# A change to a kernel

A Trainium2 kernel in raw Bass. Each change is traced through the code before it is run; then its result is given, and at the end why.

## The inputs

The reference program's inputs, by name, type and shape:

~~~text
x: float32 [625, 512]
src: int32 [20625]
dst: int32 [20625]
edge_type_2: int32 [20625]
L0_gnn_basis1: float32 [30, 512, 512]
L0_gnn_att1: float32 [2, 30]
L0_gnn_gate_w1: float32 [2, 512, 1]
L0_gnn_root1: float32 [512, 512]
L0_gnn_bias1: float32 [512]
L0_gnn_basis2: float32 [30, 512, 512]
L0_gnn_att2: float32 [2, 30]
L0_gnn_gate_w2: float32 [2, 512, 1]
L0_gnn_root2: float32 [512, 512]
L0_gnn_bias2: float32 [512]
L0_mix_W_qkv: float32 [512, 1536]
L0_mix_W_out: float32 [512, 512]
L0_mix_b_out: float32 [512]
L0_ffn_Wr: float32 [512, 8]
L0_ffn_br: float32 [8]
L0_ffn_W1: float32 [8, 512, 512]
L0_ffn_b1: float32 [8, 512]
L0_ffn_W2: float32 [8, 512, 512]
L0_ffn_b2: float32 [8, 512]
L1_gnn_W1: float32 [512, 128]
L1_gnn_b1: float32 [128]
L1_gnn_a1s: float32 [128]
L1_gnn_a1d: float32 [128]
L1_gnn_Wsk1: float32 [512, 128]
L1_gnn_bsk1: float32 [128]
L1_gnn_g1: float32 [128]
L1_gnn_be1: float32 [128]
L1_gnn_Wh1: float32 [16, 128, 512]
L1_gnn_bh1: float32 [16, 512]
L1_gnn_Wh2: float32 [16, 512, 128]
L1_gnn_bh2: float32 [16, 128]
L1_gnn_Wsk2: float32 [128, 1024]
L1_gnn_bsk2: float32 [1024]
L1_gnn_W2: float32 [128, 1024]
L1_gnn_b2: float32 [1024]
L1_gnn_a2s: float32 [1024]
L1_gnn_a2d: float32 [1024]
L1_gnn_g2: float32 [1024]
L1_gnn_be2: float32 [1024]
L1_gnn_Wsk3: float32 [1024, 512]
L1_gnn_bsk3: float32 [512]
L1_gnn_W3: float32 [1024, 512]
L1_gnn_b3: float32 [512]
L1_gnn_a3s: float32 [512]
L1_gnn_a3d: float32 [512]
L1_gnn_g3: float32 [512]
L1_gnn_be3: float32 [512]
L1_mix_Wq: float32 [512, 512]
L1_mix_Wkv: float32 [1024, 512]
L1_ffn_Wg: float32 [512, 8]
L1_ffn_W1: float32 [8, 512, 128]
L1_ffn_b1: float32 [8, 128]
L1_ffn_W2: float32 [8, 128, 512]
L1_ffn_b2: float32 [8, 512]
~~~

## The kernel

This version passes the check below. Parts that the changes do not touch are left out, as marked.

~~~python
from contextlib import ExitStack
import concourse.bass as bass
from concourse import mybir
ALU = mybir.AluOpType
ACT = mybir.ActivationFunctionType
AX_X = mybir.AxisListType.X
F32 = mybir.dt.float32
FR = mybir.dt.float32r
F16 = mybir.dt.float16
I32 = mybir.dt.int32
U32 = mybir.dt.uint32
P = 125
NT = 5
N = 625
ET = 165
SEGS = [(t, min(t + n, 165)) for k in range(0, 165, 22) for t, n in ((k, 8), (k + 8, 8), (k + 16, 6)) if t < 165]
KEY = 5760.0
# ... lines 18 to 63 left out
def build(nc, A, out):
    ctx = ExitStack()
    with ctx:
        def sb(name, shape, dt=F32):
# ... lines 68 to 72 left out
        D0 = sb("D0", [128, NT, N])
# ... lines 74 to 77 left out
        twos = sb("twos", [8, 128])
        zer = sb("zer", [128, 512], F16)
# ... lines 80 to 96 left out
        bh1 = sb("bh1", [128, 16, 4])
        bh2 = sb("bh2", [128, 16])
# ... lines 99 to 111 left out
        def fr(name, off, *dims, p=128):
            return nc.alloc_sbuf_tensor_at(name, [p, *dims], FR, offset=arena + 4 * off)
        def f32(v):
            return v.bitcast(F32)
        def ar(off, *dims, p=128):
            n = 1
            for d in dims:
                n *= d
            v = AR[0:p, off:off + n]
            if len(dims) == 1:
                return v
            names = "abcdefgh"[:len(dims)]
            return v.rearrange("p (%s) -> p %s" % (" ".join(names), " ".join(names)),
                               **{k: d for k, d in zip(names, dims)})
        oXN, oXT, oG, oZ, oW1, oW2, oR2, oRING, oA, oOT, oR1, oWO, oB = (
            0, 2560, 5120, 10240, 15440, 19536, 23632, 25680, 31824, 33872, 36400, 38448, 40496)
        s_pe, s_v, s_s, s_g = sem("s_pe"), sem("s_v"), sem("s_s"), sem("s_g")
        T, V, S, G = Queue(s_pe), Queue(s_v), Queue(s_s), Queue(s_g)
# ... lines 130 to 132 left out
        def load(name, dst, src, *after):
            s = sem("d_" + name)
            def go(d=dst, r=src, s=s):
                ye.dma_start(d, r).then_inc(s, 16)
            Y(go, *after, inc=False)
            all_loads.append((s, 16))
            return (s, 16)
        slot_free = [[], [], [], []]
        slot_at = [0]
        def take():
            i = slot_at[0]
            slot_at[0] = (i + 1) % 4
            return i
        def sl(i, a, b, p=128):
            return PS[0:p, i * 1024 + a:i * 1024 + b]
        def mm(o, l, r, start, stop, *after, inc=False):
            return T(lambda: te.matmul(o, l, r, start=start, stop=stop), *after, inc=inc)
        def chain(o, pairs, *after):
            n = len(pairs)
            for i, pr in enumerate(pairs):
                t = mm(o, pr[0], pr[1], i == 0, i == n - 1, *(after if i == 0 else ()), *pr[2:], inc=(i == n - 1))
            return t
        def wide(i, pairs, *after):
            for a, b in WIDE:
                t = chain(sl(i, a, b), [(pr[0], pr[1][:, a:b], *pr[2:]) for pr in pairs], *after)
            return t
        def ts(o, i, s1, s2, op0, op1=None, *after, q=None):
            q = q or V
            e = ge if q is G else ve
            if op1 is None:
                return q(lambda: e.tensor_scalar(o, i, s1, None, op0), *after)
            return q(lambda: e.tensor_scalar(o, i, s1, s2, op0, op1), *after)
        def tt(o, a, b, op, *after, q=None):
            q = q or V
            e = ge if q is G else ve
            return q(lambda: e.tensor_tensor(o, a, b, op), *after)
# ... lines 169 to 173 left out
        def vcopy(o, i, *after):
            return V(lambda: ve.tensor_copy(o, i), *after)
        def act(o, i, f, *after, bias=0.0, scale=1.0):
            if f == ACT.Copy:
                return S(lambda: se.activation(o, i, f, scale=scale), *after)
            return S(lambda: se.activation(o, i, f, bias=bias, scale=scale), *after)
# ... lines 180 to 212 left out
        for _ in range(3):
# ... lines 214 to 227 left out
        t_bh1 = load("bh1", bh1[:, :, :], A["bh1"])
        t_bh2 = load("bh2", bh2[:, :], A["bh2"])
        t_eb1 = load("eb1", eb1[:, :], A["eb1"])
        t_ones = G(lambda: ge.memset(ones[:, :], 1.0))
        t_nm = G(lambda: ge.memset(nmagic[:, :], -MAGIC))
        t_eps = G(lambda: ge.memset(eps[:, :], 1e-5))
        t_twos = G(lambda: ge.memset(twos[:, :], 2.0))
        t_zer = G(lambda: ge.memset(zer[:, :], 0.0))
        Am = ar(oA, 2, 4, 16, 16, p=120) if False else AR[0:120, oA:oA + 2048].rearrange(
            "p (v m t) -> p v m t", v=16, m=8)
        t_am0 = G(lambda: ge.memset(AR[0:120, oA:oA + 2048], 0.0))
        def ln_stats(src, F, c, *after):
            n = max(1, F // 512)
            w = min(F, 512)
            for j in range(n):
                t = V(lambda c=c, j=j: ve.bn_stats(st[0:P, c, 6 * j:6 * j + 6], src[0:P, c, j * w:(j + 1) * w]),
                      *(after if j == 0 else ()))
            t = V(lambda c=c: ve.bn_aggr(mv[0:P, c, :], st[0:P, c, 0:6 * n]), t)
            return act(sd[0:P, c:c + 1], mv[0:P, c, 1:2], ACT.Sqrt, t, t_eps, bias=eps[0:P, :])
        def ln_scale(src, dst, c, t):
            t = V(lambda c=c: ve.reciprocal(rs[0:P, c:c + 1], sd[0:P, c:c + 1]), t)
            return ts(dst[0:P, c, :], src[0:P, c, :], mv[0:P, c, 0:1], rs[0:P, c:c + 1], ALU.subtract, ALU.mult, t)
# ... lines 250 to 258 left out
        def ln_affine_lrelu(y, F, g, be, c, *after):
            t = ln_stats(y, F, c, *after)
            t = V(lambda c=c: ve.reciprocal(rs[0:P, c:c + 1], sd[0:P, c:c + 1]), t)
            v = y[0:P, c, :]
            t = stt(v, v, mv[0:P, c, 0:1], g[0][0:P, :], ALU.subtract, ALU.mult, t, g[1])
            t = stt(v, v, rs[0:P, c:c + 1], be[0][0:P, :], ALU.mult, ALU.add, t, be[1])
            return stt(v, v, 0.2, v, ALU.mult, ALU.max, t)
        def transposes(src, c, nk, dstT, *after, k0=0):
            i = take()
# ... lines 268 to 275 left out
        XN = ar(oXN, NT, 512)
        XT = ar(oXT, 4, N)
        def gates(lay, c, t_in):
            i = take()
            t = chain(sl(i, 0, 2, P), [(XT[:, k, c * P:(c + 1) * P], gw[:, lay, k, :]) for k in range(4)],
                      t_in, t_gw, *slot_free[i])
            t = act(gate[0:P, c, :], sl(i, 0, 2, P), ACT.Sigmoid, t)
# ... lines 283 to 285 left out
        t_xt = [transposes(XN, c, 4, XT, t_xn[c]) for c in range(NT)]
        t_gate = [gates(0, c, t_xt[c]) for c in range(NT)]
        base = sc[0:120, 0:2, 0:4]
        def build_A(lay, *after):
            for r in range(2):
                t = ts(sm[0:120, r, 0, 0:4], dmask[0:120, r, :], att[0:120, lay, r:r + 1], None, ALU.mult, None,
                       t_att, t_dm, *after)
            for v in range(16):
                t2 = vcopy(Am[:, v, :, v].rearrange("p (r j) -> p r j", r=2),
# ... lines 295 to 311 left out
        def combo_out(l, tg, o, t, *after):
            h = tg % 2
            a = act(W[l][64 * h:64 * h + 64, 0, tg // 2, :], o[0:64, :], ACT.Copy, t, *after)
            b = act(W[l][64 * h:64 * h + 64, 1, tg // 2, :], o[64:128, :], ACT.Copy, t, *after)
# ... lines 316 to 318 left out
        for k, t in enumerate((t_src, t_dst)):
            t_e.append(vcopy(ef[:, k, :], ei[:, k, :], t))
        tw = ts(ef[:, 2, :], ei[:, 2, :], 0.0, KEY - 1.0, ALU.not_equal, ALU.mult, t_typ)
        tw = ts(ef[:, 2, :], ef[:, 2, :], 1.0, None, ALU.add, None, tw)
        t_e.append(tw)
        NS = len(SEGS)
        ge_ = ar(oOT + 512, NT + 1, ET, p=P)
        ind = ar(oOT + 1536, NT, ET, p=P)
        for b in range(NT + 1):
            tw = ts(ge_[:, b, :], ef[:, 1, :], float(P * b), None, ALU.is_ge, None, *t_e)
        tw = tt(ind, ge_[:, 0:NT, :], ge_[:, 1:NT + 1, :], ALU.subtract, tw)
        cs0, cs1 = take(), take()
        for i, b0, b1 in ((cs0, 0, 3), (cs1, 3, 5)):
            tw2 = T(lambda i=i, b0=b0, b1=b1: te.matmul(
                sl(i, 0, (b1 - b0) * ET, 1), ones[0:P, 0:1], ind[:, b0:b1, :].rearrange("p b t -> p (b t)"),
                start=True, stop=True), tw, t_ones, *slot_free[i])
        fl = flags[0:1, :, :]
        for i, b0, b1 in ((cs0, 0, 3), (cs1, 3, 5)):
            for g, (u, v) in enumerate(SEGS):
                tf_ = V(lambda i=i, b0=b0, b1=b1, g=g, u=u, v=v: ve.tensor_reduce(
                    flags[0:1, g, b0:b1], sl(i, 0, (b1 - b0) * ET, 1).rearrange("p (b t) -> p b t", t=ET)[:, :, u:v],
                    AX_X, ALU.add), tw2)
        t_fl = vcopy(iflags[0:1, :, :], fl, tf_)
        slot_free[cs0] = slot_free[cs1] = [t_fl]
        oh = [(oG if k < 8 else oG + 5120) + 640 * (k % 8) for k in range(16)]
        km = ar(oOT, NT, N, p=P)
        kk = ar(oOT + 3136, NT, N, p=P)
# ... lines 346 to 349 left out
        d0_tok = [None] * NT
        d1_tok = [None] * NT
        seg_done = [[], []]
        def units(n):
            for _ in range(n):
# ... lines 355 to 364 left out
        def one_hots(g):
            u, v = SEGS[g]
            r = []
            for t in range(u, v):
                o = oh[g % 2 * 8 + t - u]
                ts(ar(o, 320, p=P).bitcast(F16)[:, 0:N], iota[0:P, :], ef[:, 0, t:t + 1], ef[:, 2, t:t + 1],
                   ALU.is_equal, ALU.mult, t_io, *t_e, *seg_done[g % 2])
                x = ts(ar(o + 320, 320, p=P).bitcast(F16)[:, 0:N], iota[0:P, :], ef[:, 1, t:t + 1], None, ALU.is_equal)
# ... lines 373 to 376 left out
        for g, (u, v) in enumerate(SEGS):
            first, last = g % 3 == 0, g % 3 == 2 or g == NS - 1
            for b in range(NT):
                T(lambda b=b, g=g: te.reg_load(regs[b], iflags[0:1, g, b:b + 1]), t_fl, inc=False)
            if first:
                for k in range(7):
                    T(lambda k=k: te.matmul(PS[0:P, k * 512:(k + 1) * 512], zer[0:P, 0:P], zer[0:P, :],
                                            start=True, stop=False, skip_group_check=True),
                      t_zer, *t_flush, inc=False)
# ... lines 386 to 396 left out
            x = T(lambda: te.matmul(PS[0:P, 0:512], zer[0:P, 0:P], zer[0:P, :], start=False, stop=True,
                                    skip_group_check=True))
            seg_done[g % 2] = [x]
            if last:
                units(2)
                t_flush, kt = [], []
                for b in range(NT):
                    kt.append(ts(km[:, b, :], PS[0:P, b * N:(b + 1) * N], 1.0 / KEY, MAGIC, ALU.mult, ALU.add, x, t_fl,
                                 *([d0_tok[b], d1_tok[b]] if g > 2 else [])))
                for b in range(NT):
                    k = km[:, b, :]
                    a = act(k, k, ACT.Identity, kt[b], t_nm, bias=nmagic[0:P, :])
                    o = D0[0:P, b, :] if g <= 2 else kk[:, b, :]
                    c = stt(o, k, -KEY, PS[0:P, b * N:(b + 1) * N], ALU.mult, ALU.add, a)
                    t_flush.append(c)
                    if g <= 2:
# ... lines 413 to 419 stand in the diff
            units(14 if last else 0 if first else 16)
        units(256)
        t_cb2 = unit[1][0]
        t_cbs = unit[1]
        t_D = [d0_tok, d1_tok]
        for i in range(4):
            slot_free[i] = list(t_flush) + list(t_cbs)
        t_adj_end = list(t_flush) + list(d0_tok) + list(d1_tok) + list(t_cbs)
        Wqkv = ar(oRING, 4, 1536)
        t_wqkv = load("wqkv", Wqkv, A["L0_mix_W_qkv"].rearrange("(k p) n -> p k n", p=128), *ring_done)
        R1 = ar(oR2, 4, 512)
        t_r1 = load("r1", R1, A["L0_gnn_root1"].rearrange("(k p) n -> p k n", p=128))
        def phi(o, i, tmpb, t, *after):
            a = ts(tmpb, i, 0.0, None, ALU.min, None, t, *after)
            b = act(tmpb, tmpb, ACT.Exp, a)
            return stt(o, i, 0.0, tmpb, ALU.max, ALU.add, b)
        def mix(got, Wq, Wk, Wv, vscale, oq, ot, okv, okr, t_w, t_in, *after):
            qT = ar(oq, 4, N)
            tb = [ar(ot + 625 * i, 625) for i in range(2)]
            KV = ar(okv, 4, 128)
            KS = ar(okv + 512, 4, 128)
            kr = ar(okr, NT, 512)
            vr = ar(okr + 2560, NT, 4, 130)
            tz = G(lambda: ge.memset(KV, 0.0), *after)
            t1 = G(lambda: ge.memset(vr[0:P, :, :, 128:129], 1.0), *after)
            tq, tkv = [], []
            tfree = [[], []]
            for m in range(4):
                i = take()
                t = wide(i, [(Wq[:, k, m * 128:(m + 1) * 128], XT[:, k, :]) for k in range(4)], t_w, *t_in, *slot_free[i])
# ... lines 450 to 454 left out
            for c in range(NT):
                i = take()
                for j, Wx in enumerate((Wk, Wv)):
                    t = chain(sl(i, 512 * j, 512 * j + 512, P), [(XT[:, k, c * P:(c + 1) * P], Wx(k)) for k in range(4)],
                              *slot_free[i])
                b = act(vr[0:P, c, :, 0:128], sl(i, 512, 1024, P).rearrange("p (m e) -> p m e", m=4), ACT.Copy, t, *after,
# ... lines 461 to 464 left out
                tkv += [a, b]
                yield
            tb_ = []
            for m in range(4):
                if m % 2 == 0:
                    i = take()
                o = sl(i, m % 2 * 512, m % 2 * 512 + 129)
                t = chain(o, [(kr[0:P, c, m * 128:(m + 1) * 128], vr[0:P, c, m, 0:129]) for c in range(NT)],
                          t1, *tkv, *slot_free[i])
                a = vcopy(KV[0:64, m, 0:64], o[0:64, 0:64], t, tz)
                b = vcopy(KV[64:128, m, 64:128], o[64:128, 64:128], t, tz)
                d = ts(KS[:, m, :], bmask[:, :], o[:, 128:129], None, ALU.mult, None, t, t_bm)
# ... lines 477 to 481 left out
        GX = ar(oG, 2, NT, 8, 4, 16)
        ZT = ar(oZ, 2, 4, N)
        def gx_rows(src, c, t_g, *after):
            r_ = []
            for r in range(2):
                o = GX[0:P, r, c, :, :, :].rearrange("p v j t -> p j v t")
                i = src[0:P, c, :].rearrange("p (j v t) -> p j v t", j=4, v=8)
                if r:
                    r_.append(S(lambda c=c, o=o, i=i: se.activation(o, i, ACT.Copy, scale=gate[0:P, c, 1:2]), t_g, *after))
                else:
                    r_.append(ts(o, i, gate[0:P, c, 0:1], None, ALU.mult, None, t_g, *after))
            return r_
        def z_mul(t_gx, *after):
            D = (D0, D1)
            tz = []
            for r in range(2):
                for kc in range(4):
                    i = take()
                    gxv = GX[0:P, r, :, 2 * kc:2 * kc + 2, :, :].rearrange("p c v j t -> p c (v j t)")
                    t = wide(i, [(gxv[:, d, :], D[r][0:P, d, :]) for d in range(NT)],
# ... lines 502 to 511 left out
        for _ in mix(got, Wqkv[:, :, 0:512], lambda k: Wqkv[:, k, 512:1024], lambda k: Wqkv[:, k, 1024:1536], 1.0,
                     oOT, oOT + 2500, oA, 5060, t_wqkv, t_xt, *t_z, *t_adj_end):
            pass
        qT, KV, KS, tq, tkv, tb, tfree = got
        t_gx2 = []
        t_lay1 = []
        for c in range(NT):
            i = take()
            cs = slice(c * P, (c + 1) * P)
            t = chain(sl(i, 0, 512, P), [(ZT[:, r, k, cs], W[0][:, r, k, :]) for r in range(2) for k in range(4)]
                      + [(XT[:, k, cs], R1[:, k, :]) for k in range(4)] + [(ones[0:1, 0:P], bias1)],
                      *t_z, *w_tok[0], t_r1, t_b1, t_ones, *slot_free[i])
            t_lay1.append(t)
            t = act(XN[0:P, c, :], sl(i, 0, 512, P), ACT.Relu, t, *t_gx)
            slot_free[i] = [t]
            t_xt[c] = transposes(XN, c, 4, XT, t)
            t_gate[c] = gates(1, c, t_xt[c])
            t_gx2 += gx_rows(XN, c, t_gate[c], *t_z, *tkv)
# ... lines 530 to 535 left out
        for m in range(4):
            i, j = take(), take()
            wide(i, [(KV[:, m, :], qT[:, m, :])], *tkv, *tq, *slot_free[i])
            t = wide(j, [(KS[:, m, :], qT[:, m, :])], *slot_free[j])
            a = ts(tb[m % 2], sl(j, 0, N), 1e-6, None, ALU.add, None, t, *tfree[0], *tfree[1])
            b = V(lambda z=tb[m % 2]: ve.reciprocal(z, z), a)
            t = tt(OT[:, m, :], sl(i, 0, N), tb[m % 2], ALU.mult, b)
# ... lines 543 to 547 left out
        for c in range(NT):
            i = take()
            cs = slice(c * P, (c + 1) * P)
            t = chain(sl(i, 0, 512, P), [(ZT[:, r, k, cs], W[1][:, r, k, :]) for r in range(2) for k in range(4)]
                      + [(XT[:, k, cs], R2[:, k, :]) for k in range(4)] + [(OT[:, k, cs], WO[:, k, :]) for k in range(4)]
# ... lines 553 to 555 left out
            t = tt(X[0:P, c, :], X[0:P, c, :], sl(i, 0, 512, P), ALU.add, t, *t_xn)
            slot_free[i] = [t]
            t_x1.append(t)
        exp_off = [oW1, oRING, oG, oW2]
        exp_free = [t_l2, tq + tkv, t_z2, t_l2]
# ... lines 561 to 572 left out
        C, MN = D0, D1
        t_c = []
        for b in range(NT):
            t = tt(C[0:P, b, :], D0[0:P, b, :], D1[0:P, b, :], ALU.add, *t_z2, q=G)
            bs = slice(b * P, (b + 1) * P)
            t = tt(C[0:P, b, bs], C[0:P, b, bs], ident[0:P, 0:P], ALU.add, t, t_id, q=G)
            t_c.append(ts(MN[0:P, b, :], C[0:P, b, :], 0.0, BIG, ALU.is_equal, ALU.mult, t))
        t_xn = ln_rows(X, XN, 512, [[a, b] for a, b in zip(t_x1, t_l2)])
        t_xt = [transposes(XN, c, 4, XT, t_xn[c], *t_l2) for c in range(NT)]
        def softmax8(wx, t_wx, br, *after):
            i = take()
            L = sl(i, 0, 40, P).rearrange("p (c e) -> p c e", e=8)
            for c in range(NT):
                pairs = [(XT[:, k, c * P:(c + 1) * P], wx[:, k, :]) for k in range(4)]
                if br is not None:
                    pairs.append((ones[0:1, 0:P], br))
                t = chain(L[:, c, :], pairs, t_wx, *after, t_xt[c], *slot_free[i])
            mx, sm_, rc = sc[0:P, 0, :], sc[0:P, 1, :], sc[0:P, 2, :]
            a = V(lambda: ve.tensor_reduce(mx, L, AX_X, ALU.max), t)
            b = tt(sm[0:P, 0, :, :], L, mx.unsqueeze(2).to_broadcast([P, NT, 8]), ALU.subtract, a)
            slot_free[i] = [b]
            d = act(sm[0:P, 1, :, :], sm[0:P, 0, :, :], ACT.Exp, b)
            e = V(lambda: ve.tensor_reduce(sm_, sm[0:P, 1, :, :], AX_X, ALU.add), d)
            f = V(lambda: ve.reciprocal(rc, sm_), e)
            g = tt(sm[0:P, 2, :, :], sm[0:P, 1, :, :], rc.unsqueeze(2).to_broadcast([P, NT, 8]), ALU.mult, f)
            for c in range(NT):
                h = V(lambda c=c: ve.max(sm[0:P, 3, c, :], sm[0:P, 2, c, :]), g)
# ... lines 600 to 602 left out
        for c in range(NT):
            ti = V(lambda c=c: ve.max_index(smi[0:P, c, :], sm[0:P, 3, c, :], sm[0:P, 2, c, :]), t)
        t = vcopy(sc[0:P, 3, :], smi[0:P, :, 0], ti)
        for c in range(NT):
            tg = ts(sm[0:P, 4, c, :], iota8[0:P, :], sc[0:P, 3, c:c + 1], sm[0:P, 3, c, 0:1], ALU.is_equal, ALU.mult,
                    t, t_i8)
        for c in range(NT):
            t_m = ts(sm[0:P, 5, c, :], iota8[0:P, :], sc[0:P, 3, c:c + 1], None, ALU.is_equal, None, t, t_i8)
# ... lines 611 to 618 left out
        slot_free[i] = [t_gmT]
# ... lines 620 to 633 left out
        slot_free[i] = [t]
# ... lines 635 to 646 left out
        slot_free[i] = [t_kr]
# ... lines 648 to 655 left out
        h1 = [ar(oXN + 1536 + 512 * q, 4, 128) for q in range(2)]
        ysh = [fr("ysh%d" % q, oXT + 1024 * q, 512) for q in range(2)]
        ysl = [fr("ysl%d" % q, oXT + 1024 * q + 512, 512) for q in range(2)]
# ... lines 659 to 663 left out
        def sel(q, e, j):
            for c in range(NT):
                a = ts(Sx[q][:, c, :], iota[0:P, 0:128], float(1024 * e + j), key[0:P, c:c + 1], ALU.add, ALU.is_equal,
                       *after0, *S_free[q])
            return a
        def selT(q, e, j):
            return ts(PTx[q][:, :], krow, float(1024 * e + j), pcol[:, 0:1], ALU.subtract, ALU.is_equal, *after0,
                      *PT_free[q])
        def gather(q, tS):
            for k in range(4):
                for c in range(NT):
                    for w, x in enumerate((XH, XL)):
# ... lines 676 to 680 left out
            a = act(xs[q][:, :, :].rearrange("p k s -> p (k s)"), BG, ACT.Copy, t, *xs_free[q])
            g_free[:] = [a]
            return a
        def up(e, q, hq, t_in):
            w1 = exp_tok[e][0]
            for f in range(4):
                t = chain(BH[:, f * 128:(f + 1) * 128], [(w1[:, k, f * 128:(f + 1) * 128], xs[q][:, k, :]) for k in range(4)],
# ... lines 688 to 690 left out
        def relu(e, hq, t):
            for f in range(4):
                a = ts(h1[hq][:, f, :], BH[:, f * 128:(f + 1) * 128], fb1[:, e, f:f + 1], 0.0, ALU.add, ALU.max, t, t_fb1,
# ... lines 694 to 696 left out
        def down(e, hq, yq, t_in):
            w2 = exp_tok[e][1]
            t = chain(BY, [(h1[hq][:, f, :], w2[:, f, :]) for f in range(4)], t_in, exp_tok[e][3], *y_free)
            h1_free[hq] = [t]
            a = act(ysh[yq][:, :], BY, ACT.Copy, t, *ys_free[yq], *after0)
            b = tt(ysl[yq][:, :], BY, f32(ysh[yq][:, :]), ALU.subtract, a)
            y_free[:] = [b]
            return t, b
        def back(pq, yq, t_in):
            for c in range(NT):
                for w, y in enumerate((ysh, ysl)):
# ... lines 708 to 714 left out
        nreg = {q: ctx.enter_context(e.register("rows_%d" % k)) for k, (q, e) in enumerate(((T, te), (V, ve), (S, se)))}
        for c in range(NT):
            T(lambda c=c: te.matmul(PS[0:P, 512 * c:512 * c + 512], zer[0:P, 0:P], zer[0:P, :], start=True,
# ... lines 718 to 720 left out
        for e in range(8):
# ... lines 722 to 725 left out
            th = up(e, q, 0, t_xs)
            if e < 7:
                t_xs = gather((e + 1) % 2, tS)
            tr = relu(e, 0, th)
            tw, ty = down(e, 0, q, tr)
# ... lines 731 to 733 left out
            for qq, en in ((T, te), (V, ve), (S, se)):
                qq(lambda en=en, r=nreg[qq], e=e: en.reg_load(r, icnt[0:1, e:e + 1]), t_cnt, inc=False)
            for j in range(128, N, 128):
                for qq in (T, V, S):
# ... lines 738 to 743 left out
                tw, ty2 = down(e, 1, (q + 1) % 2, a)
                tb_ = back(2, (q + 1) % 2, (tP2, ty2))
            for j in range(128, N, 128):
                for qq in (T, V, S):
                    qq.end()
            exp_free[e % 4] = [tw]
# ... lines 750 to 752 left out
        for c in range(NT):
            t_acc[c] = stt(X[0:P, c, :], PS[0:P, 512 * c:512 * c + 512], sm[0:P, 3, c, 0:1], X[0:P, c, :], ALU.mult, ALU.add,
# ... lines 755 to 757 left out
        t_ffn = tb_
        oWH, oW1C, oSG, oXA, oBV, oPT, oHM, oTM, oE = 31824, 40016, 40016, 41284, 15440, 22112, oRING, 25304, 28432
# ... lines 760 to 762 left out
        s_wh = [sem("wh%d" % i) for i in range(4)]
        wh_free = [list(t_l2) + [t_cb2]] * 4
        wh = []
        def load_heads(g):
            s = g % 4
            a = ar(oWH + 2048 * s, 2, 512)
            b = ar(oWH + 2048 * s + 1024, 2, 4, 128)
            def go1(g=g, a=a, s=s):
                ye.dma_start(a, A["L1_gnn_Wh1"][2 * g:2 * g + 2].rearrange("h p n -> p h n")).then_inc(s_wh[s], 16)
            Y(go1, *wh_free[s], inc=False)
            for j in range(2):
                def go2(g=g, b=b, s=s, j=j):
                    ye.dma_start(b[:, j, :, :], A["L1_gnn_Wh2"][2 * g + j].rearrange("(k p) n -> p k n", p=128)).then_inc(s_wh[s], 16)
                Y(go2, inc=False)
            wh.append((a, b, (s_wh[s], 48 * (g // 4 + 1))))
        t_mq = load("mq", Wq1, A["WqT"].rearrange("(k p) n -> p k n", p=128), *t_l2, t_cb2)
        t_mkv = load("mkv", Wkv1, A["WkvT"].rearrange("(k p) n -> p k n", p=128), *t_l2, t_cb2)
        load_heads(0)
        t_wc1 = load("wc1", WC[:, 0, :, :], A["L1_gnn_W1"].rearrange("(k p) n -> p k n", p=128), *t_l2, t_gmT, t_ffn)
        t_wc2 = load("wc2", WC[:, 1, :, :], A["L1_gnn_Wsk1"].rearrange("(k p) n -> p k n", p=128), *t_l2, t_gmT, t_ffn)
        bv, t_bv = {}, {}
        o_ = oBV
        for nm, F in (("a1s", 128), ("a1d", 128), ("g1", 128), ("be1", 128), ("a2s", 1024), ("a2d", 1024), ("g2", 1024),
                      ("be2", 1024), ("a3s", 512), ("a3d", 512), ("g3", 512), ("be3", 512)):
            bv[nm] = ar(o_, F)
            t_bv[nm] = load(nm, bv[nm], A["L1_gnn_" + nm].rearrange("(a n) -> a n", a=1).to_broadcast([128, F]), t_ffn)
            o_ += F
        bb1 = ar(41912, 128, p=2)
        t_bb1 = [load("bb1a", bb1[0:1, :], A["L1_gnn_b1"].rearrange("(a n) -> a n", a=1), t_ffn),
                 load("bb1b", bb1[1:2, :], A["L1_gnn_bsk1"].rearrange("(a n) -> a n", a=1), t_ffn)]
        t_xn = ln_rows(X, XN, 512, [[a, t_ffn] for a in t_acc])
        t_xt = [transposes(XN, c, 4, XT, t_xn[c], t_ffn) for c in range(NT)]
        PT = ar(oPT, NT, N)
        tM = ar(oTM, NT, N)
        E = ar(oE, NT, N)
        wab = [None, ar(oPT, 4, 128), ar(31640, 1, 128), ar(oSG, 8, 128)]
        def score_weights(l, Wk, K, scr, t_w, *after):
            t = None
            for k in range(K):
                for j, a in enumerate(("a%ds" % l, "a%dd" % l)):
                    t = ttr(scr, Wk(k), bv[a], 0.0, ALU.mult, ALU.add, wa[:, j, k:k + 1], *t_w, t_bv[a], *after,
                            *([t] if t else []))
            for k in range(K):
                t2 = ts(wab[l][:, k, :], ones[:, :], wa[:, 0, k:k + 1], None, ALU.mult, None, t, t_ones, *after)
            return t2
        def scores(l, xT, K, t_wa, *after):
            i, j = take(), take()
            t = wide(i, [(wab[l][:, k, :], xT[:, k, :]) for k in range(K)], t_wa, *after, *slot_free[i])
            for c in range(NT):
                t2 = chain(sl(j, c, c + 1, P), [(xT[:, k, c * P:(c + 1) * P], wa[:, 1, k:k + 1]) for k in range(K)],
                           *slot_free[j])
            for c in range(NT):
                m = ttr(tM[0:P, c, :], sl(i, 0, N, P), MN[0:P, c, :], -3e38, ALU.add, ALU.max, sc[0:P, 2, c:c + 1], t,
                        t_c[c], *after)
            slot_free[i] = [m]
            d = vcopy(sc[0:P, 1, :], sl(j, 0, NT, P), t2)
            slot_free[j] = [d]
            m = tt(sc[0:P, 3, :], sc[0:P, 2, :], sc[0:P, 1, :], ALU.add, m, d)
            m = stt(sc[0:P, 4, :], sc[0:P, 3, :], 0.2, sc[0:P, 3, :], ALU.mult, ALU.max, m)
            m = tt(sc[0:P, 5, :], sc[0:P, 1, :], sc[0:P, 4, :], ALU.subtract, m)
            m = stt(sc[0:P, 6, :], sc[0:P, 1, :], 0.2, sc[0:P, 4, :], ALU.mult, ALU.subtract, m)
            return m, t
        def numerators(c, t):
            a = act(E[0:P, c, :], tM[0:P, c, :], ACT.Exp, t, bias=sc[0:P, 5, c:c + 1])
            b = act(tM[0:P, c, :], tM[0:P, c, :], ACT.Exp, bias=sc[0:P, 6, c:c + 1], scale=0.2)
            x = tt(E[0:P, c, :], E[0:P, c, :], tM[0:P, c, :], ALU.max, a, b)
            x = ttr(E[0:P, c, :], E[0:P, c, :], C[0:P, c, :], 0.0, ALU.mult, ALU.add, sc[0:P, 7, c:c + 1], x)
            x = V(lambda c=c: ve.reciprocal(sc[0:P, 8, c:c + 1], sc[0:P, 7, c:c + 1]), x)
            return ts(tM[0:P, c, 0:P], ident[0:P, 0:P], sc[0:P, 8, c:c + 1], None, ALU.mult, None, x)
        def coefs(c, x, t_s):
            i = take()
            for s in range(NT):
                y = mm(sl(i, s * 128, s * 128 + P, P), E[0:P, c, s * P:(s + 1) * P], tM[0:P, c, 0:P], True, True, x,
                       *slot_free[i], inc=(s == NT - 1))
            y = evac(c, PT[0:P, :, c * P:(c + 1) * P],
                     sl(i, 0, 640, P).rearrange("p (s d) -> p s d", s=NT)[:, :, 0:P], y, t_s)
            slot_free[i] = [y]
            return y
        h1r = ar(oXN, NT, 128)
        x1r = ar(oXN + 640, NT, 128)
        x1T = ar(oXN + 1280, 1, N)
        acc = ar(oXN + 1920, 625)
        got = []
# ... lines 846 to 852 stand in the diff
            t = chain(sl(i, 0, 128, P), [(XT[:, k, c * P:(c + 1) * P], WC[:, 0, k, :]) for k in range(4)], t_wc1, *t_xt,
                      *slot_free[i])
# ... lines 855 to 860 stand in the diff
                next(steps)
        t_pt = []
        for c in range(NT):
            t_pt.append(coefs(c, t_nm[c], t_s))
            next(steps)
        t_mw = slot_free[(slot_at[0] + 3) % 4]
        for q in range(1, 4):
            wh_free[q] = list(t_mw)
            load_heads(q)
        tl = []
        for c in range(NT):
            i = take()
            cs = slice(c * P, (c + 1) * P)
            t = chain(sl(i, 0, 128, P), [(PT[0:P, s, cs], h1r[0:P, s, :]) for s in range(NT)]
                      + [(XT[:, k, cs], WC[:, 1, k, :]) for k in range(4)] + [(ones[0:2, 0:P], bb1)],
                      *t_pt, *t_h, t_wc2, *t_bb1, *slot_free[i])
            t_agg1 = t
            t = act(x1r[0:P, c, :], sl(i, 0, 128, P), ACT.Copy, t)
            slot_free[i] = [t]
            tl.append(ln_affine_lrelu(x1r, 128, (bv["g1"], t_bv["g1"]), (bv["be1"], t_bv["be1"]), c, t))
        for _ in steps:
# ... lines 882 to 887 stand in the diff
            cs = slice(c * P, (c + 1) * P)
            for m in range(4):
                mm(sl(i, m * 128, (m + 1) * 128, P), qT[:, m, cs], KV[:, m, :], True, True, *tkv, *tq, *slot_free[i])
            for m in range(4):
                t = mm(sl(i, 512 + 2 * m, 514 + 2 * m, P), qT[:, m, cs],
                       KS[:, m, :].rearrange("p (h e) -> p h e", h=2)[:, :, 0], True, True, inc=(m == 3))
            a = ts(sm[0:P, 0, c, :], sl(i, 512, 520, P), 1e-6, None, ALU.add, None, t)
            b = V(lambda c=c: ve.reciprocal(sm[0:P, 1, c, :], sm[0:P, 0, c, :]), a)
            z = tb[c % 2][0:P, 0:512]
            a = tt(z.rearrange("p (h e) -> p h e", h=8), sl(i, 0, 512, P).rearrange("p (h e) -> p h e", h=8),
                   sm[0:P, 1, c, :].unsqueeze(2).to_broadcast([P, 8, 64]), ALU.mult, b, *tfree[0], *tfree[1])
            slot_free[i] = [a]
# ... lines 900 to 993 stand in the diff
        W3C = ar(oWH, 2, 8, 512)
        t_w3 = [load("w3c", W3C[:, 0, :, :], A["L1_gnn_W3"].rearrange("(k p) n -> p k n", p=128), *t_head),
                load("w3d", W3C[:, 1, :, :], A["L1_gnn_Wsk3"].rearrange("(k p) n -> p k n", p=128), *t_head)]
        bb3 = ar(oXT + 512, 512, p=2)
        h2r = ar(oG, NT, 1024)
        x2r = ar(oZ, NT, 1024)
        t_sc, t_s = scores(2, x1a.unsqueeze(1), 1, t_wa, t_xa, *t_head)
        t_h, t_nm = [], []
        for c in range(NT):
            i = take()
            for j in range(2):
                t = chain(sl(i, 512 * j, 512 * j + 512, P), [(x1a[:, c * P:(c + 1) * P], W2C[:, 512 * j:512 * j + 512])],
                          t_xa, *t_w2c, *slot_free[i])
            t_nm.append(numerators(c, t_sc))
            t = act(h2r[0:P, c, :], sl(i, 0, 1024, P), ACT.Copy, t, *t_xm)
            slot_free[i] = [t]
            t_h.append(t)
        t_pt = [coefs(c, t_nm[c], t_s) for c in range(NT)]
        t_wa = score_weights(3, lambda k: W3C[:, 0, k, :], 8, E[:, 0, 0:512], t_w3, *t_pt, *sg_free[0], *sg_free[1])
        tl = []
        for c in range(NT):
            i = take()
            cs = slice(c * P, (c + 1) * P)
            for j in range(2):
                js = slice(512 * j, 512 * j + 512)
                t = chain(sl(i, 512 * j, 512 * j + 512, P), [(PT[0:P, s, cs], h2r[0:P, s, js]) for s in range(NT)]
                          + [(x1a[:, cs], W2C[:, 1024 + 512 * j:1536 + 512 * j]), (ones[0:2, 0:P], bb2[:, js])],
                          *t_pt, *t_h, *t_bb2, *slot_free[i])
            t_agg2 = t
            t = act(x2r[0:P, c, :], sl(i, 0, 1024, P), ACT.Copy, t, *t_xm)
            slot_free[i] = [t]
            tl.append(ln_affine_lrelu(x2r, 1024, (bv["g2"], t_bv["g2"]), (bv["be2"], t_bv["be2"]), c, t))
        x2T = ar(oG, 8, N)
# ... lines 1027 to 1030 left out
        h3r = ar(oZ, NT, 512)
        x3r = ar(oZ + 2560, NT, 512)
        t_sc, t_s = scores(3, x2T, 8, t_wa, *t_x2T, t_agg2)
        t_h, t_nm = [], []
        for c in range(NT):
            i = take()
            t = chain(sl(i, 0, 512, P), [(x2T[:, k, c * P:(c + 1) * P], W3C[:, 0, k, :]) for k in range(8)], *t_w3, *t_x2T,
                      *slot_free[i])
            t_h3 = t
            t_nm.append(numerators(c, t_sc))
            t = act(h3r[0:P, c, :], sl(i, 0, 512, P), ACT.Copy, t, *t_x2T)
            slot_free[i] = [t]
            t_h.append(t)
        t_pt = [coefs(c, t_nm[c], t_s) for c in range(NT)]
        t_bb3 = [load("bb3a", bb3[0:1, :], A["L1_gnn_b3"].rearrange("(a n) -> a n", a=1), t_agg2),
                 load("bb3b", bb3[1:2, :], A["L1_gnn_bsk3"].rearrange("(a n) -> a n", a=1), t_agg2)]
        EW1 = ar(oRING, 4, 8, 128)
        EW2 = ar(oWH, 8, 512)
        t_ew = [load("ew1_%d" % k, EW1[:, k, :, :], A["L1_ffn_W1"][:, k * 128:(k + 1) * 128, :].rearrange("e p f -> p e f"),
                     *t_pt) for k in range(4)]
        t_ew2 = load("ew2", EW2, A["L1_ffn_W2"].rearrange("e p n -> p e n"), t_h3, t_wa)
        eb2 = ar(oXT, 512, p=8)
        t_eb2 = load("eb2", eb2, A["L1_ffn_b2"], t_agg2)
        XT = ar(oBV, 4, N)
        t_x3, t_xn, t_xt = [], [], []
        for c in range(NT):
            i = take()
            cs = slice(c * P, (c + 1) * P)
            t = chain(sl(i, 0, 512, P), [(PT[0:P, s, cs], h3r[0:P, s, :]) for s in range(NT)]
                      + [(x2T[:, k, cs], W3C[:, 1, k, :]) for k in range(8)] + [(ones[0:2, 0:P], bb3)],
                      *t_pt, *t_h, *t_bb3, *slot_free[i])
            t_agg3 = t
            t = act(x3r[0:P, c, :], sl(i, 0, 512, P), ACT.Copy, t, *t_x2T)
            slot_free[i] = [t]
            if c:
                t_xt.append(transposes(XN, c - 1, 4, XT, t_xn[c - 1], t_wa))
            t = ln_affine_lrelu(x3r, 512, (bv["g3"], t_bv["g3"]), (bv["be3"], t_bv["be3"]), c, t)
            t_x3.append(tt(X[0:P, c, :], X[0:P, c, :], x3r[0:P, c, :], ALU.add, t, *t_xm))
            t = ln_stats(X, 512, c, t_x3[c])
# ... lines 1070 to 1075 stand in the diff
        t = tt(sm[0:P, 4, :, 0:2], top, sc[0:P, 1, :].unsqueeze(2).to_broadcast([P, NT, 2]), ALU.mult, t)
        dg = ar(oG, 2, NT, P, p=P)
        TP = [ar(oG + 1250 + 625 * i, 625) for i in range(2)]
        tt_ = []
        for j in range(2):
            for c in range(NT):
                td = ts(dg[:, j, c, :], ident[0:P, 0:P], sm[0:P, 4, c, j:j + 1], None, ALU.mult, None, t, t_agg3)
            i = take()
            for c in range(NT):
                for a, b in ([(c * P, (c + 1) * P)] if c < 4 else [(500, 512), (512, 625)]):
                    x = mm(sl(i, a, b), ones[0:P, :], dg[:, j, c, a - c * P:b - c * P], True, True, td, *slot_free[i],
                           inc=(b == N))
            y = vcopy(TP[j], sl(i, 0, N), x, t_agg3)
            slot_free[i] = [y]
            tt_.append(y)
        GB = [ar(oG + 2500 + 625 * i, 625) for i in range(4)]
        HS = ar(oZ, 8, N)
# ... lines 1093 to 1101 stand in the diff
                gs.append(act(GB[2 * q + j], GB[2 * q + j], ACT.Gelu, b, t_eb1, bias=eb1[:, e:e + 1]))
            slot_free[i] = [b]
            t = tt(HS[:, e, :], GB[2 * q], GB[2 * q + 1], ALU.add, *gs, *t_x3)
            gfree[q] = [t]
            t_hs.append(t)
# ... lines 1107 to 1114 stand in the diff
                ye.dma_start(out[c * P:(c + 1) * P, :], X[0:P, c, :]).then_inc(s_out, 16)
            Y(go, t, inc=False)
        block = ctx.enter_context(nc.Block())
        @block.sync
        def _(eng):
            Y.run(eng)
            eng.wait_ge(s_out, 16 * NT)
        @block.tensor
        def _(eng):
            T.run(eng)
        @block.vector
        def _(eng):
            V.run(eng)
        @block.scalar
        def _(eng):
            S.run(eng)
        @block.gpsimd
        def _(eng):
            G.run(eng)
_PLAIN = ["x", "L0_gnn_basis1", "L0_gnn_root1", "L0_gnn_bias1", "L0_gnn_basis2", "L0_gnn_root2", "L0_gnn_bias2",
          "L0_mix_W_qkv", "L0_mix_W_out", "L0_mix_b_out", "L0_ffn_Wr", "L0_ffn_br", "L0_ffn_W1", "L0_ffn_W2", "L0_ffn_b2",
          "L1_gnn_W1", "L1_gnn_b1", "L1_gnn_a1s", "L1_gnn_a1d", "L1_gnn_Wsk1", "L1_gnn_bsk1", "L1_gnn_g1", "L1_gnn_be1",
          "L1_gnn_Wh1", "L1_gnn_Wh2", "L1_gnn_Wsk2", "L1_gnn_bsk2", "L1_gnn_W2", "L1_gnn_b2", "L1_gnn_a2s", "L1_gnn_a2d",
          "L1_gnn_g2", "L1_gnn_be2", "L1_gnn_Wsk3", "L1_gnn_bsk3", "L1_gnn_W3", "L1_gnn_b3", "L1_gnn_a3s", "L1_gnn_a3d",
          "L1_gnn_g3", "L1_gnn_be3", "L1_ffn_Wg", "L1_ffn_W1", "L1_ffn_W2", "L1_ffn_b2"]
def kernel(**inputs):
# ... lines 1141 to 1151 left out
    a["bh1"] = g["L1_gnn_bh1"].reshape(16, 4, 128).transpose(2, 0, 1)
    a["bh2"] = g["L1_gnn_bh2"].T
# ... lines 1154 to 1165 left out
    for name, v in a.items():
        v = np.ascontiguousarray(v)
        arrays[f"in_{name}"] = v
        args[name] = nc.dram_tensor(f"in_{name}", v.shape, mb.dt.from_np(v.dtype), kind="ExternalInput").ap()
# ... lines 1170 to 1173 left out
~~~

## The check

Each version is built for the chip and then run in the instruction-level simulator with its race detector on. The run must end, and the outputs must be finite and agree with the reference within bounds. A version can fail by a data race, a semaphore race, a deadlock, NaN or inf, wrong values, a read of memory that it has not written, or a refusal by the build. The simulator fills memory that was never written with NaN and refuses most reads of bytes that still belong to an earlier tile.

## Change 1, to the kernel above

~~~diff
--- before.py
+++ after.py
@@ -413,7 +413,7 @@
                         d0_tok[b] = c
                         d1_tok[b] = G(lambda b=b, k=k: ge.tensor_copy(D1[0:P, b, :], k), a)
                     else:
-                        d0_tok[b] = tt(D0[0:P, b, :], D0[0:P, b, :], kk[:, b, :], ALU.add, c, d0_tok[b], q=G)
+                        d0_tok[b] = tt(D0[0:P, b, :], D0[0:P, b, :], kk[:, b, :], ALU.add, c, d0_tok[b], q=V if g == NS - 1 else G)
                         d1_tok[b] = tt(D1[0:P, b, :], D1[0:P, b, :], k, ALU.add, a, d1_tok[b], q=G)
             if g + 2 < NS:
                 t_oh[g + 2] = one_hots(g + 2)
@@ -846,7 +846,6 @@
         steps = mix(got, Wq1, lambda k: Wkv1[:, k, 0:512], lambda k: Wkv1[:, k, 512:1024], 1.0 / N,
                     oG, oG + 2500, oG + 3750, oZ, t_mq, t_xt + [t_mkv], t_ffn)
         t_wa = score_weights(1, lambda k: WC[:, 0, k, :], 4, E[:, 0, 0:128], [t_wc1], t_ffn)
-        t_sc, t_s = scores(1, XT, 4, t_wa, t_ffn, *t_xt)
         t_h, t_nm = [], []
         for c in range(NT):
             i = take()
@@ -855,6 +854,7 @@
             t = act(h1r[0:P, c, :], sl(i, 0, 128, P), ACT.Copy, t, *t_xt)
             slot_free[i] = [t]
             t_h.append(t)
+        t_sc, t_s = scores(1, XT, 4, t_wa, t_ffn, *t_xt)
         for c in range(NT):
             t_nm.append(numerators(c, t_sc))
             if c < 4:
@@ -882,6 +882,78 @@
             pass
         qT, KV, KS, tq, tkv, tb, tfree = got
         t_x1T = [transposes(x1r, c, 1, x1T, tl[c]) for c in range(NT)]
+        W2C = ar(oXT, 2048)
+        t_w2c = [load("w2c", W2C[:, 0:1024], A["L1_gnn_W2"], t_agg1),
+                 load("w2d", W2C[:, 1024:2048], A["L1_gnn_Wsk2"], t_agg1)]
+        bb2 = ar(oXN, 1024, p=2)
+        t_bb2 = [load("bb2a", bb2[0:1, :], A["L1_gnn_b2"].rearrange("(a n) -> a n", a=1), *t_x1T, t_agg1),
+                 load("bb2b", bb2[1:2, :], A["L1_gnn_bsk2"].rearrange("(a n) -> a n", a=1), *t_x1T, t_agg1)]
+        NP = N + 1
+        x1h, x1l = fr("x1h", oPT, NP), fr("x1l", oPT + 632, NP)
+        HMh = [fr("HMh%d" % i, (oTM, oG)[i], 4, NP) for i in range(2)]
+        HMl = [fr("HMl%d" % i, (oTM, oG)[i] + 4 * NP, 4, NP) for i in range(2)]
+        tmp = [ar(o, NP) for o in (oPT + 1264, oPT + 1904, oTM + 8 * NP, oTM + 8 * NP + 640)]
+        wsp = [[fr("wh%s%d" % (x, q), oZ + 1024 + 1024 * (2 * q + i), 1024) for i, x in enumerate("hl")] for q in range(2)]
+        sg = [ar(oSG + 640 * i, 625) for i in range(2)]
+        hm_free = [[*t_pt, t_agg1], None]
+        sg_free = [[t_agg1], [t_agg1]]
+        ws_free = [[tkv, tkv] for _ in range(2)]
+        tmp_free = [[*t_pt, t_agg1] for _ in range(4)]
+        t_pad = [act(v, zer[:, 0:1], ACT.Copy, t_zer, t_agg1) for v in (x1h[:, N:NP], x1l[:, N:NP])]
+        t = act(x1h[:, 0:N], x1T[:, 0, :], ACT.Copy, *t_x1T, t_agg1)
+        t_x1s = tt(x1l[:, 0:N], x1T[:, 0, :], f32(x1h[:, 0:N]), ALU.subtract, t, *t_x1T)
+        def split_weights(h, k):
+            w = wh[h // 2]
+            q = h % 2
+            hi, lo = wsp[q]
+            v = w[1][:, q, :, :].rearrange("p k n -> p (k n)") if k else w[0][:, q, :]
+            ks = slice(512 * k, 512 * k + 512)
+            a = act(hi[:, ks], v, ACT.Copy, w[2], *ws_free[q][k])
+            b = tt(lo[:, ks], v, f32(hi[:, ks]), ALU.subtract, a, w[2], *ws_free[q][k], q=G)
+            if q and k:
+                wh_free[(h // 2) % 4] = [a, b]
+                if h // 2 + 4 < 8:
+                    load_heads(h // 2 + 4)
+            return b
+        def thrice(i, trios, *after):
+            for a, b in ((0, 314), (314, NP)):
+                t = chain(sl(i, 198 + a, 198 + b), [(l, r[:, a:b]) for lh, ll, rh, rl in trios for l, r in ((lh, rh), (lh, rl), (ll, rh))],
+                          *after)
+            return t
+        def head_first(h, tw):
+            q = h % 2
+            hi, lo = wsp[q]
+            th = []
+            for f in range(4):
+                i = take()
+                fs = slice(f * 128, (f + 1) * 128)
+                t = thrice(i, [(hi[:, fs], lo[:, fs], x1h, x1l)], tw, t_x1s, *t_pad, *slot_free[i])
+                if f >= 2:
+                    t = ts(tmp[f], sl(i, 198, 824), bh1[:, h, f:f + 1], 0.0, ALU.add, ALU.max, t, t_bh1, *tmp_free[f])
+                else:
+                    t = act(tmp[f], sl(i, 198, 824), ACT.Relu, t, t_bh1, *tmp_free[f], bias=bh1[:, h, f:f + 1])
+                slot_free[i] = [t]
+                a = act(HMh[q][:, f, :], tmp[f], ACT.Copy, t, *hm_free[q])
+                b = tt(HMl[q][:, f, :], tmp[f], f32(HMh[q][:, f, :]), ALU.subtract, a, *hm_free[q])
+                tmp_free[f] = [b]
+                th += [a, b]
+            ws_free[q][0] = th[-2:]
+            return th
+        def head_second(h, th):
+            q = h % 2
+            hi, lo = wsp[q]
+            i = take()
+            ks = [slice(512 + k * 128, 640 + k * 128) for k in range(4)]
+            t = thrice(i, [(hi[:, ks[k]], lo[:, ks[k]], HMh[q][:, k, :], HMl[q][:, k, :]) for k in range(4)], *th, *slot_free[i])
+            hm_free[q] = ws_free[q][1] = [t]
+            a = act(sg[q], sl(i, 198, 198 + N), ACT.Sigmoid, t, t_bh2, *sg_free[q], bias=bh2[:, h:h + 1])
+            slot_free[i] = [a]
+            if h == 0:
+                sg_free[q] = [vcopy(acc, sg[q], a)]
+            else:
+                sg_free[q] = [tt(acc, acc, sg[q], ALU.add, a)]
+            return sg_free[q][0]
+        tw = [split_weights(0, 0), None]
         t_xm = []
         for c in range(NT):
             i = take()
@@ -900,94 +972,21 @@
             t = stt(X[0:P, c, :], z, float(N), X[0:P, c, :], ALU.mult, ALU.add, a, *t_xn)
             tfree[c % 2] = [t]
             t_xm.append(t)
-        W2C = ar(oXT, 2048)
-        t_w2c = [load("w2c", W2C[:, 0:1024], A["L1_gnn_W2"], t_agg1),
-                 load("w2d", W2C[:, 1024:2048], A["L1_gnn_Wsk2"], t_agg1)]
-        bb2 = ar(oXN, 1024, p=2)
-        t_bb2 = [load("bb2a", bb2[0:1, :], A["L1_gnn_b2"].rearrange("(a n) -> a n", a=1), *t_x1T, t_agg1),
-                 load("bb2b", bb2[1:2, :], A["L1_gnn_bsk2"].rearrange("(a n) -> a n", a=1), *t_x1T, t_agg1)]
-        NP = N + 1
-        x1h, x1l = fr("x1h", oPT, NP), fr("x1l", oPT + 632, NP)
-        HMh = [fr("HMh%d" % i, (oTM, oG)[i], 4, NP) for i in range(2)]
-        HMl = [fr("HMl%d" % i, (oTM, oG)[i] + 4 * NP, 4, NP) for i in range(2)]
-        tmp = [ar(o, N) for o in (oPT + 1264, oPT + 1904, oTM + 8 * NP, oTM + 8 * NP + 640)]
-        wsp = [[fr("wh%s%d" % (x, q), oZ + 1024 + 1024 * (2 * q + i), 1024) for i, x in enumerate("hl")] for q in range(2)]
-        sg = [ar(oSG + 640 * i, 625) for i in range(2)]
-        hm_free = [[*t_pt, t_agg1], [*t_pt, t_agg1, *t_xm]]
-        sg_free = [[t_agg1], [t_agg1]]
-        ws_free = [[[*t_xm], [*t_xm]] for _ in range(2)]
-        tmp_free = [[*t_pt, t_agg1] for _ in range(4)]
-        t_wa = score_weights(2, lambda k: W2C[:, 0:1024], 1, ar(oZ, 1024), t_w2c, *t_xm, *t_pt)
-        t_pad = [act(v, zer[:, 0:v.shape[1] if len(v.shape) == 2 else 4], ACT.Copy, t_zer, *hm_free[1])
-                 for v in (x1h[:, N:NP], x1l[:, N:NP])]
-        for q in range(2):
-            for v in (HMh[q], HMl[q]):
-                t_pad.append(act(v[:, :, N], zer[:, 0:4], ACT.Copy, t_zer, *hm_free[1]))
-        t = act(x1h[:, 0:N], x1T[:, 0, :], ACT.Copy, *t_x1T, t_agg1)
-        t_x1s = tt(x1l[:, 0:N], x1T[:, 0, :], f32(x1h[:, 0:N]), ALU.subtract, t, *t_x1T)
-        def split_weights(h, k):
-            w = wh[h // 2]
-            q = h % 2
-            hi, lo = wsp[q]
-            v = w[1][:, q, :, :].rearrange("p k n -> p (k n)") if k else w[0][:, q, :]
-            ks = slice(512 * k, 512 * k + 512)
-            a = act(hi[:, ks], v, ACT.Copy, w[2], *ws_free[q][k])
-            b = tt(lo[:, ks], v, f32(hi[:, ks]), ALU.subtract, a, w[2], *ws_free[q][k])
-            if q and k:
-                wh_free[(h // 2) % 4] = [a, b]
-                if h // 2 + 4 < 8:
-                    load_heads(h // 2 + 4)
-            return b
-        def thrice(i, trios, *after):
-            for a, b in ((0, 512), (512, NP)):
-                t = chain(sl(i, a, b), [(l, r[:, a:b]) for lh, ll, rh, rl in trios for l, r in ((lh, rh), (lh, rl), (ll, rh))],
-                          *after)
-            return t
-        def head_first(h, tw):
-            q = h % 2
-            hi, lo = wsp[q]
-            th = []
-            for f in range(4):
-                i = take()
-                fs = slice(f * 128, (f + 1) * 128)
-                t = thrice(i, [(hi[:, fs], lo[:, fs], x1h, x1l)], tw, t_x1s, *t_pad, *slot_free[i])
-                if f == 3:
-                    t = ts(tmp[f], sl(i, 0, N), bh1[:, h, f:f + 1], 0.0, ALU.add, ALU.max, t, t_bh1, *tmp_free[f])
-                else:
-                    t = act(tmp[f], sl(i, 0, N), ACT.Relu, t, t_bh1, *tmp_free[f], bias=bh1[:, h, f:f + 1])
-                slot_free[i] = [t]
-                a = act(HMh[q][:, f, 0:N], tmp[f], ACT.Copy, t, *hm_free[q])
-                b = tt(HMl[q][:, f, 0:N], tmp[f], f32(HMh[q][:, f, 0:N]), ALU.subtract, a, *hm_free[q])
-                tmp_free[f] = [b]
-                th += [a, b]
-            ws_free[q][0] = th[-2:]
-            return th
-        def head_second(h, th):
-            q = h % 2
-            hi, lo = wsp[q]
-            i = take()
-            ks = [slice(512 + k * 128, 640 + k * 128) for k in range(4)]
-            t = thrice(i, [(hi[:, ks[k]], lo[:, ks[k]], HMh[q][:, k, :], HMl[q][:, k, :]) for k in range(4)], *th, *slot_free[i])
-            hm_free[q] = ws_free[q][1] = [t]
-            a = act(sg[q], sl(i, 0, N), ACT.Sigmoid, t, t_bh2, *sg_free[q], bias=bh2[:, h:h + 1])
-            slot_free[i] = [a]
-            if h == 0:
-                sg_free[q] = [vcopy(acc, sg[q], a)]
-            else:
-                sg_free[q] = [tt(acc, acc, sg[q], ALU.add, a)]
-            return sg_free[q][0]
-        tw = [split_weights(0, 0), split_weights(0, 1)]
+        hm_free[1] = [*t_pt, t_agg1, *t_xm]
         th = None
         for h in range(17):
+            tf_ = tw[0]
+            if h < 15:
+                tw[0] = split_weights(h + 1, 0)
             if h < 16:
-                th_ = head_first(h, tw[0])
-            if h < 15:
-                tw = [split_weights(h + 1, 0), tw[1]]
+                ts2 = split_weights(h, 1)
+                th_ = head_first(h, tf_)
             if h:
                 t_ac = head_second(h - 1, [*th, tw[1]])
-                if h < 16:
-                    tw[1] = split_weights(h, 1)
+            else:
+                t_wa = score_weights(2, lambda k: W2C[:, 0:1024], 1, ar(oZ, 1024), t_w2c, *t_xm, *t_pt)
             th = th_
+            tw[1] = ts2
         x1a = ar(oXA, N)
         t_xa = stt(x1a, acc, 1.0 / 16.0, x1T[:, 0, :], ALU.mult, ALU.mult, t_ac)
         t_head = [*hm_free[0], *hm_free[1], t_ac]
@@ -1070,6 +1069,10 @@
             t_xn.append(ln_scale(X, XN, c, t))
         t_xt.append(transposes(XN, 4, 4, XT, t_xn[4], t_wa))
         t = softmax8(wg, t_wg, None)
+        up0 = []
+        for e in range(2):
+            i = take()
+            up0.append((i, wide(i, [(EW1[:, k, e, :], XT[:, k, :]) for k in range(4)], *t_ew, *t_xt, *slot_free[i])))
         top = sm[0:P, 3, :, 0:2]
         t = tt(sc[0:P, 0, :], sm[0:P, 3, :, 0], sm[0:P, 3, :, 1], ALU.add, t)
         t = V(lambda: ve.reciprocal(sc[0:P, 1, :], sc[0:P, 0, :]), t)
@@ -1093,9 +1096,12 @@
         gfree = [[], []]
         t_hs = []
         for e in range(8):
-            i = take()
             q = e % 2
-            t = wide(i, [(EW1[:, k, e, :], XT[:, k, :]) for k in range(4)], *t_ew, *t_xt, *slot_free[i])
+            if e < 2:
+                i, t = up0[e]
+            else:
+                i = take()
+                t = wide(i, [(EW1[:, k, e, :], XT[:, k, :]) for k in range(4)], *t_ew, *t_xt, *slot_free[i])
             gs = []
             for j in range(2):
                 b = tt(GB[2 * q + j], sl(i, 0, N), TP[j], ALU.mult, t, *tt_, *gfree[q])
@@ -1107,8 +1113,8 @@
         s_out = sem("s_out")
         for c in range(NT):
             i = take()
-            t = chain(sl(i, 0, 512, P), [(HS[:, e, c * P:(c + 1) * P], EW2[:, e, :]) for e in range(8)]
-                      + [(twos[:, 0:P], eb2)], t_ew2, *t_hs, t_eb2, t_twos, *slot_free[i])
+            t = chain(sl(i, 0, 512, P), [(HS[:, e, c * P:(c + 1) * P], EW2[:, e, :], t_hs[e]) for e in range(8)]
+                      + [(twos[:, 0:P], eb2)], t_ew2, t_eb2, t_twos, *slot_free[i])
             t = tt(X[0:P, c, :], X[0:P, c, :], sl(i, 0, 512, P), ALU.add, t, *t_xn)
             slot_free[i] = [t]
             def go(c=c):
~~~

### Trace

1. Hunks, in order.
   - Adjacency flush: the D0 add goes to V when `g == NS - 1`.
   - Layer 1: `scores(1, ...)` moves below the h1r loop, which reorders `take()`.
   - The head section (W2C/bb2 loads, x1h/x1l, HM, tmp, wsp, helpers) moves above the `t_xm` loop. tmp grows to NP=626 and the PSUM window becomes 198..824. HM pads go. The lo split moves to G, f=2 relu moves to V, and first waits on wsp become `tkv`.
   - `hm_free[1]` is set after the `t_xm` loop, the head loop is reordered, and `score_weights(2)` moves inside it.
   - `up0`: two expert matmuls are issued early and used at e=0,1.
   - The final chain waits on `t_hs[e]` per pair.

2. D0 add. `range(0,165,22)` gives k=0..154: seven triples plus (154,162),(162,165), so NS=23. The last g is 22, and `last` holds through `g == NS - 1`. Does V read D0 before G finished the g=20 add? The add still waits on `d0_tok[b]`, a G token, and on `c`. kk is rewritten at g=22 only after `kt`, which waits for both old tokens. `t_adj_end` and `t_D` list d0_tok and d1_tok separately, so no printed consumer infers D0 from G order. Some consumers of `t_D` are left out.

3. scores(1). Previously two takes and then five, now five and then two; seven either way, so `slot_at` is the same afterwards. The h1r chain needs t_wc1, t_xt and its slot_free, none from scores. `numerators` gets t_sc, now defined before its loop; `coefs` gets t_s before PT overwrites wab[1] at oPT. `t_mw` reads the last taken slot after four plus five `next(steps)`, still the mix's last one. Closed.

4. Addresses of the moved buffers, in words. W2C is 2560..4608; its loads wait for t_agg1, a PE token issued after every XT reader of the mix, and matmuls complete in program order. bb2 is 0..1024 over h1r/x1r; its loads wait t_x1T and t_agg1. x1h is 22112..22738, x1l 22744..23370, tmp[0] 23376..24002, tmp[1] 24016..24642, HM[0] 25304..30312, tmp[2] 30312..30938, tmp[3] 30952..31578, below wab[2] at 31640. The widened tmp overlaps nothing. PT, tM and E were there before, and `[*t_pt, t_agg1]` covers them. The x1h and x1l writes wait for t_agg1.

5. HM[1] is 5120..10128, over qT, tb, KV, KS, which the `t_xm` loop reads. Its entry is None at first. Is it used as None? `head_first` is first called after `hm_free[1] = [*t_pt, t_agg1, *t_xm]`; only `split_weights(0, 0)` runs before, and it does not touch hm_free. Pads formerly used `*hm_free[1]`; they now use t_agg1, enough for the oPT area.

6. wsp is 11264..15360, over kr (10240..12800) and vr (12800..15400). The wait fell from t_xm to tkv. Is tkv the list of KV copies, or the per-c list of kr/vr writes? The `got` assignment is left out. However `mm(..., qT, KV[:, m, :], ..., *tkv, *tq, ...)` has no other wait for the KV contents, so tkv must carry the KV/KS copies a, b, d, each waiting on the chain that reads kr and vr. The last such copy follows the last kr/vr read. The score scratch 10240..11264 stays off wsp.

7. PSUM window. (0,314) maps to 198..512 and (314,626) to 512..824. Each part lies inside one bank, with even counts 314 and 312, in a 1024-word slot. Relu reads 198..824, all written. Column 625 is then relu(0·w + bias), finite. `HMh[q][:, f, :]` and HMl write all 626 columns, which replaces the removed pads. `head_second` reads 198..823. The x1h/x1l column 625 is written by t_pad. Closed.

8. lo split on G: v, hi and lo are all in SBUF, legal for GpSimd. It waits a, w[2] and ws_free. PE waits on b, which itself waited on a, so hi and lo are both ready. Pool cores may run ahead of one another, but none of these reads another Pool output; each consumer waits on a completion count.

9. Head loop by hand.
   - h=0: tf_=split(0,0); split(1,0) and split(0,1) with tkv; head_first(0); score_weights(2).
   - h=1: split(2,0) waits ws_free[0][0], set by head_first(0), whose f=3 tokens follow all four f matmuls. split(1,1) frees wh slot 0 and calls load_heads(4). head_first(1) waits t_xm. head_second(0) gets tw[1]=split(0,1).
   - h=7: split(8,0) needs wh[4], appended at h=1. split(7,1) is the last read of group 3.
   - h=8: split(8,1) waits ws_free[0][1] from head_second(6), issued at h=7; HM[0] waits the same token.
   - h=16: only head_second(15), with split(15,1).

   Group g is reloaded after split(odd,1); earlier splits of that group precede it on both S and G. Could S block? Each wait points at work queued earlier or at a load whose trigger came earlier, so there is no cycle. W3C overwrites wh after t_head, whose last matmul waited for the last G split.

10. score_weights(2) writes wa, wab[2] and oZ..oZ+1024 after t_xm, t_w2c and t_pt. scores(1), which read wa, lies ahead of t_xm's matmuls on T. Its t_wa is consumed only later by scores(2).

11. up0. Call the softmax slot s0; up0 takes s1 and s2; the TP pair takes s3 and s0. At e=0 the loop sets `slot_free[i]` for s1, at e=1 for s2, then e=2 takes s1 and e=3 takes s2. Does anything take s1 between? No, only two takes lie there. s0 was released by b in softmax8. Operands wait `*t_ew, *t_xt`, and `t` from softmax8 is kept for the next tt.

12. Final chain. `mm(..., *pr[2:], ...)` puts t_hs[e] on pair e; the twos/eb2 pair is covered by waits at i=0. Reused slots still wait for V's b. PSUM groups do not interleave on T. Closed.

13. Weighing: no fault found. The riskiest new access is the early write of wsp over kr/vr, closed by `*ws_free[q][k]` holding tkv, whose content is inferred from the KV readers. Next comes the missing HM pad, closed by the full-width writes. The forecast is that it passes.

Verdict before the run: it passes the check (chance of passing: 88 in 100).

### Result

The version failed with a data race.

~~~text
RaceCondition: Single-core race (core 0)
READ(AR_49) without proper synchronization with prior op WRITE(AR_49) which is DVE instruction #1070, but this READ is only synchronized with DVE instructions through #1069.
Prior Instruction I-11325 : DVE TensorTensor wait:S[s_s]>=423 out=[dt.float32@AR_49_set+1920:[[42048, 128], [1, 625]]] in=[dt.float32@AR_49_set+1920:[[42048, 128], [1, 625]], dt.float32@AR_49_set+40016:[[42048, 128], [1, 625]]] op=AluOpType.add  update:S[s_v]++1
Current Instruction I-11327 : DVE TensorTensor wait:S[s_s]>=424 out=[dt.float32@AR_49_set+1920:[[42048, 128], [1, 625]]] in=[dt.float32@AR_49_set+1920:[[42048, 128], [1, 625]], dt.float32@AR_49_set+40656:[[42048, 128], [1, 625]]] op=AluOpType.add  update:S[s_v]++1
~~~

## Trying a fix

I-11325 writes `acc` at 1920 (`oXN + 1920`) as DVE #1070 and reads `sg[0]` at 40016: head 14. I-11327 adds `sg[1]` at 40656, head 15, waiting only for `s_s` at 424, so it is ordered through DVE #1069. At h=16 no `head_first` lies between these adds. Before, `split_weights(15, 1)` put a V subtraction after head 14's add, and head 15's matmul waited for it. The change's `q=G` split, now issued before head 14's add, removes that path. Earlier adds remain ordered by the next `head_first`: ACT copies wait for its V relu before the sigmoid. The repair must supply the missing accumulator edge. The other buffer's `sg_free` is exactly the previous add's token; waiting there keeps the split on G.

~~~diff
--- before.py
+++ after.py
@@ -952,5 +952,5 @@
                 sg_free[q] = [vcopy(acc, sg[q], a)]
             else:
-                sg_free[q] = [tt(acc, acc, sg[q], ALU.add, a)]
+                sg_free[q] = [tt(acc, acc, sg[q], ALU.add, a, *sg_free[1 - q])]
             return sg_free[q][0]
         tw = [split_weights(0, 0), None]
~~~

Heads alternate between two buffers, so `sg_free[1 - q]` always holds the immediately preceding copy or add on V. Every update of `acc` then waits for the previous write, including head 15's. That token belongs to an instruction issued earlier, so it brings no cycle, extra count or space. The main risk is a later fault hidden by this stop, in the third GNN layer or the early expert matmuls; their printed waits appear complete. Chance of passing: 88 in 100.

The patched version passed the check.

The pass confirms that the missing edge on `acc` was the fault and that none hid behind it in the check; the patched version was not run on a chip. `*sg_free[1 - q]` cures it by ordering the real dependence. For earlier heads it repeats an order already held, and it takes back nothing of the change. The try's "exactly the previous add's token" fails at head 1, where it is the token of `vcopy(acc, sg[q], a)`.

## Why change 1 failed

A read-after-write on the Vector engine needs a wait or an explicit drain: the Trainium skill's Vector engine page reports that, on trn2, consecutive unsynchronised operations can read the tail of the previous output stale. The pair has neither a covering wait nor a drain. Before the change, `tw[1] = split_weights(h, 1)` after `head_second` gave the last matmuls a V token beyond the preceding add. Whether the last sigmoid finishes early enough to expose it was not run.

The trace in hindsight. Step 9 is incomplete. It ran the loop through h=16, where it lists only `head_second(15)`, with `split(15,1)`, but it followed waits for splits, HM and deadlock and never the accumulator `acc`. Step 8 judged `q=G` by its operands and by who reads the result, not by what the old V token also proved. The move ahead of `head_second` and the change of queue would each have removed that proof alone.

Listing the V instructions between the last two adds would have shown none. Step 13's "no fault found" is false, and it rests on that gap.

To carry over. When an instruction moves to another queue or ahead of another instruction on its queue, check which accesses, running sums among them, were ordered only through its token. Walk the last loop trip, where intervening work drops out.
